# A change to a kernel

A Trainium2 kernel in raw Bass. Each change is traced through the code before it is run; then its result is given, and at the end why.

## The inputs

The reference program's inputs, by name, type and shape:

~~~text
L0_attn_data: float32 [2, 512, 512]
L0_attn_weight: float32 [512, 512]
L0_attn_mask: int32 [512, 512]
L0_ffn_w_gate: float32 [1376, 512]
L0_ffn_b_gate: float32 [1376]
L0_ffn_w_up: float32 [1376, 512]
L0_ffn_b_up: float32 [1376]
L0_ffn_w_down: float32 [512, 1376]
L0_ffn_b_down: float32 [512]
L1_attn_Wqkv: float32 [512, 384]
L1_attn_bqkv: float32 [384]
L1_attn_Wo: float32 [128, 512]
L1_attn_bo: float32 [512]
L1_ffn_w_gate: float32 [1376, 512]
L1_ffn_w_up: float32 [1376, 512]
L1_ffn_w_down: float32 [512, 1376]
~~~

## The kernel

This version passes the check below. Parts that the changes do not touch are left out, as marked.

~~~python
from contextlib import ExitStack
import concourse.bass as bass
from concourse import mybir
P = 128
D = 512
KC = D // P
SEQ = 512
TT = SEQ // P
NSTREAM = 2
INTER = 1376
NI = -(-INTER // P)
BLK = 32
EPS = 1e-5
QSCALE = 128.0
ATT_SCALE = 1.0 / float(P) ** 0.5
NPASS = 2 * NSTREAM
ALU = mybir.AluOpType
ACT = mybir.ActivationFunctionType
F32 = mybir.dt.float32
F32R = mybir.dt.float32r
BF16 = mybir.dt.bfloat16
I16 = mybir.dt.int16
I32 = mybir.dt.int32
AX = mybir.AxisListType.X
def build_two_layers(nc, x_in, w_mix, mask, ffn_gu, ffn_d, b_gate, b_up, b_down, w_qkv, b_qk, b_v,
                     w_o, b_o, identity, block_ones, out):
    with ExitStack() as ctx:
        def sb(name, shape, dt=F32):
            return ctx.enter_context(nc.sbuf_tensor(name, shape, dt))
        def sem(name):
            return ctx.enter_context(nc.semaphore(name))
# ... lines 32 to 52 left out
        stage = sb("stage", [P, KC, D])
        maskb = sb("maskb", [P, KC, D], I32)
# ... lines 55 to 60 left out
        qkv = sb("qkv", [P, 3, SEQ])
        qkv_hi = sb("qkv_hi", [P, 3, SEQ], F32R)
        qkv_lo = sb("qkv_lo", [P, 3, SEQ], F32R)
        prob = sb("prob", [P, TT, SEQ])
        out_mag = y
        out_sgn = prob[:].rearrange("p a b -> p (a b)").bitcast(BF16).rearrange("p (t b) -> p t b", t=TT)[:, :, 0:SEQ]
        ident = sb("ident", [P, P])
        ones_blk = sb("ones_blk", [P, P])
        blk_rows = sb("blk_rows", [P, KC * D // BLK])
        keep = sb("keep", [P, KC, D // BLK])
        bg = sb("bg", [P, NI])
        bu = sb("bu", [P, NI])
        bd = sb("bd", [P, D])
        bqk = sb("bqk", [P, 2])
        bv = sb("bv", [P, P])
        bo = sb("bo", [P, D])
        stats = sb("stats", [P, 2, TT, 6])
        mv = sb("mv", [P, 2, TT, 2])
        var_eps = sb("var_eps", [P, 2, TT])
        rstd = sb("rstd", [P, 2, TT])
        neg_mr = sb("neg_mr", [P, TT])
        neg_mr0 = sb("neg_mr0", [P, TT])
        minus_half = sb("minus_half", [P, TT])
        row_max = sb("row_max", [P, TT])
        neg_max = sb("neg_max", [P, TT])
        row_sum = sb("row_sum", [P, TT])
        inv_sum = sb("inv_sum", [P, TT])
        acc = ctx.enter_context(nc.psum_tensor("acc", [P, TT, D], F32))
        ring = ctx.enter_context(nc.psum_tensor("ring", [P, 4, 512], F32))
        x_loaded = [sem(f"x_loaded{t}") for t in range(NSTREAM * TT)]
        mask_loaded, mix_loaded, const_loaded, bias_loaded, attw_loaded = map(
            sem, ["mask_loaded", "mix_loaded", "const_loaded", "bias_loaded", "attw_loaded"])
        gu_loaded = [sem(f"gu_loaded{i}") for i in range(2)]
        d_loaded = [sem(f"d_loaded{i}") for i in range(2)]
        stored = sem("stored")
        in_stats, in_aggr, in_var, in_rstd = map(sem, ["in_stats", "in_aggr", "in_var", "in_rstd"])
        y_ready, transposed, xT_hi_ready, xT_lo_ready = map(
            sem, ["y_ready", "transposed", "xT_hi_ready", "xT_lo_ready"])
        acc_ready, z_ready, mag_ready, sgn_ready, out_mag_ready, out_sgn_ready, out_stats, out_aggr, out_var, out_rstd, out_nmr, u_ready, x_updated = map(
            sem, ["acc_ready", "z_ready", "mag_ready", "sgn_ready", "out_mag_ready", "out_sgn_ready", "out_stats", "out_aggr", "out_var", "out_rstd",
                  "out_nmr", "u_ready", "x_updated"])
        blk_summed, blk_spread, keep_ready, mix_hi_ready = map(
            sem, ["blk_summed", "blk_spread", "keep_ready", "mix_hi_ready"])
        mix_lo_ready = [sem(f"mix_lo_ready{k}") for k in range(KC)]
        masked = [sem(f"masked{k}") for k in range(KC)]
        wgu_hi_ready, wgu_lo_ready, wd_hi_ready, wd_lo_ready = map(
            sem, ["wgu_hi_ready", "wgu_lo_ready", "wd_hi_ready", "wd_lo_ready"])
        gate_ready, up_ready, down_done, silu_done, prod_ready, g_hi_ready, g_ready, trunc_step = map(
            sem, ["gate_ready", "up_ready", "down_done", "silu_done", "prod_ready", "g_hi_ready",
                  "g_ready", "trunc_step"])
        attw_hi_ready, attw_lo_ready = sem("attw_hi_ready"), sem("attw_lo_ready")
        qk_prod, qk_full, qk_hi_ready, qk_lo_ready = map(sem, ["qk_prod", "qk_full", "qk_hi_ready", "qk_lo_ready"])
        v_prod, v_full, v_hi_ready, v_lo_ready = map(sem, ["v_prod", "v_full", "v_hi_ready", "v_lo_ready"])
        scored, maxed, max_scaled, exp_done, sum_inverted, prob_ready = map(
            sem, ["scored", "maxed", "max_scaled", "exp_done", "sum_inverted", "prob_ready"])
        prob_transposed, pT_hi_ready, pT_lo_ready = map(
            sem, ["prob_transposed", "pT_hi_ready", "pT_lo_ready"])
        mixed, oT_hi_ready, oT_lo_ready = map(sem, ["mixed", "oT_hi_ready", "oT_lo_ready"])
        half_set, nmr0_ready, x_updated_last = map(sem, ["half_set", "nmr0_ready", "x_updated_last"])
        def f32(ap):
            return ap.bitcast(F32)
        def pass_bank(p):
            return (2 * NI * p) % 4
        def bank(r):
            return ring[:, r % 4, :]
        def tok(t):
            return slice(t * P, (t + 1) * P)
        def wait_acc_free(eng, n, t):
            if 1 <= n <= 6:
                eng.wait_ge(z_ready, 4 * (n - 1) + t + 1)
            elif n == 7:
                eng.wait_ge(out_sgn_ready, t // 2 + 1)
        def mask_weights(eng, k):
            return eng.tensor_tensor(f32(maskb[:, k]).rearrange("p (b c) -> p b c", c=BLK),
                                     stage[:, k].rearrange("p (b c) -> p b c", c=BLK),
                                     keep[:, k].unsqueeze(2).broadcast_to([P, D // BLK, BLK]), ALU.mult)
        def wait_down(eng, p, i, off=0):
            if i == 1 and p > 0:
                eng.wait_ge(acc_ready, 4 * (p + 1 if p <= NSTREAM else p + 3) + TT)
            elif i >= 2 or p > 0:
                eng.wait_ge(down_done, off + ((NI - 1) * p + max(i - 1, 0)))
        n_out = [1, 2, 5, 6]
        n_in = [3, 4, 7, None]
        block = ctx.enter_context(nc.Block())
        @block.sync
        def _(sp):
            for t in range(TT):
                sp.dma_start(x[:, t], x_in[t]).then_inc(x_loaded[t], 16)
            sp.dma_start(ident[:], identity).then_inc(const_loaded, 16)
            sp.dma_start(ones_blk[:], block_ones).then_inc(const_loaded, 16)
            sp.dma_start(maskb[:], mask).then_inc(mask_loaded, 16)
            sp.dma_start(stage[:], w_mix).then_inc(mix_loaded, 16)
            for t in range(TT, 2 * TT):
                sp.dma_start(x[:, t], x_in[t]).then_inc(x_loaded[t], 16)
            for i in range(2):
                sp.dma_start(raw_gu[:, i], ffn_gu[0, i]).then_inc(gu_loaded[i], 16)
                sp.dma_start(raw_d[:, i], ffn_d[0, i]).then_inc(d_loaded[i], 16)
            for dst, src in ((bg, b_gate), (bu, b_up), (bd, b_down), (bqk, b_qk), (bv, b_v), (bo, b_o)):
                sp.dma_start(dst[:], src).then_inc(bias_loaded, 16)
            for k in range(KC):
                sp.wait_ge(masked[k], 1)
            sp.dma_start(stage[:, 0:3].rearrange("p a b -> p (a b)"), w_qkv).then_inc(attw_loaded, 16)
            sp.dma_start(stage[:, 3], w_o).then_inc(attw_loaded, 16)
            def load_gu(layer, i, g, par):
                sp.wait_ge(wgu_lo_ready, g - 1)
                sp.dma_start(raw_gu[:, par], ffn_gu[layer, i]).then_inc(gu_loaded[par], 16)
            def load_d(layer, i, g, par):
                sp.wait_ge(wd_lo_ready, g - 1)
                sp.dma_start(raw_d[:, par], ffn_d[layer, i]).then_inc(d_loaded[par], 16)
            for p in range(NPASS):
                g0, layer = NI * p, p // NSTREAM
                def load(i):
                    if p > 0 or i >= 2:
                        load_d(layer, i, g0 + i, (g0 + i) % 2)
                    if i + 2 < NI:
                        load_gu(layer, i + 2, g0 + i + 2, (g0 + i) % 2)
                    elif p + 1 < NPASS:
                        load_gu((p + 1) // NSTREAM, i + 2 - NI, g0 + i + 2, (g0 + i) % 2)
                load(0)
                load(1)
                with sp.Fori(0, (NI - 5) // 2) as j:
                    for i in (2, 3):
                        load_d(layer, 2 * j + i, 2 * j + (g0 + i), (g0 + i) % 2)
                        load_gu(layer, 2 * j + (i + 2), 2 * j + (g0 + i + 2), (g0 + i) % 2)
                for i in range(NI - 3, NI):
                    load(i)
            for t in range(NSTREAM * TT):
                if TT <= t < TT + 2:
                    sp.wait_ge(x_updated_last, t - TT + 1)
                else:
                    sp.wait_ge(x_updated, 3 * NSTREAM * TT + t + 1 - (2 if t >= TT else 0))
                sp.dma_start(out[t], x[:, t]).then_inc(stored, 16)
            sp.wait_ge(stored, 16 * NSTREAM * TT)
        @block.gpsimd
        def _(pool):
            G = nc.gpsimd
            G.memset(minus_half[:], -0.5).then_inc(half_set, 1)
            pool.wait_ge(half_set, 1)
            def before(n):
                pool.wait_ge(in_var, n + 1)
                G.tensor_tensor(rstd[:, 0], var_eps[:, 0], minus_half[:], ALU.pow).then_inc(in_rstd, 1)
            def after(n):
                pool.wait_ge(out_var, n + 1)
                G.tensor_tensor(rstd[:, 1], var_eps[:, 1], minus_half[:], ALU.pow).then_inc(out_rstd, 1)
            def split_gu_lo(g, par):
                pool.wait_ge(wgu_hi_ready, g + 1)
                G.tensor_tensor(wgu_lo[:, par].rearrange("p a k m -> p (a k m)"), raw_gu[:, par],
                                f32(wgu_hi[:, par].rearrange("p a k m -> p (a k m)")),
# ... lines 209 to 238 left out
            def attention(s):
                n = 3 + s
                after(n)
                for t in range(TT):
                    pool.wait_ge(u_ready, 4 * n + t + 1)
                    x_t = x[:, 4 * (n % 2) + t]
                    G.tensor_tensor(x_t, x_t, z[:, t], ALU.add).then_inc(x_updated, 1)
                before(n + 2)
            before(0)
            for k in range(KC // 2, KC):
                pool.wait_ge(keep_ready, 1)
                pool.wait_ge(mix_loaded, 16)
                mask_weights(G, k).then_inc(masked[k], 1)
            for k in range(KC // 2, KC):
                pool.wait_ge(mix_hi_ready, k + 1)
                G.tensor_tensor(wide_lo[:, k], f32(maskb[:, k]), f32(wide_hi[:, k]), ALU.subtract).then_inc(mix_lo_ready[k], 1)
            before(1)
            for g in range(2):
# ... lines 257 to 273 left out
        def _(act):
            def split_gu_hi(g, par):
                act.wait_ge(gu_loaded[par], (g // 2 + 1) * 16 if isinstance(g, int) else g * 8 + (16 - 8 * par))
                src = raw_gu[:, par].rearrange("p (a b) -> p a b", a=2)
                nc.scalar.copy(wgu_hi[:, par].rearrange("p a k m -> p a (k m)"), src).then_inc(wgu_hi_ready, 1)
# ... lines 279 to 281 left out
            def xT_hi_tiles(n, r, tiles=range(TT)):
                s = n % 2
                for t in tiles:
                    act.wait_ge(transposed, 4 * n + t + 1)
                    nc.scalar.copy(xT_hi[:, s, :, tok(t)],
                                   bank(r + t).rearrange("p (k m) -> p k m", k=KC)).then_inc(xT_hi_ready, 1)
            def copy_result(n):
                for t in range(TT):
                    act.wait_ge(acc_ready, 4 * n + t + 1)
                    if n >= 1:
                        act.wait_ge(x_updated, 4 * (n - 1) + t + 1)
                    nc.scalar.copy(z[:, t], acc[:, t]).then_inc(z_ready, 1)
            def normalise(n, tiles=range(TT)):
                for t in tiles:
                    act.wait_ge(out_nmr, n + 1 + (t // 2 if n == 7 else 0))
                    nc.scalar.activation(z[:, t], z[:, t], ACT.Identity, bias=neg_mr[:, t:t + 1],
                                         scale=rstd[:, 1, t:t + 1]).then_inc(u_ready, 1)
# ... lines 299 to 358 left out
            def attention(s):
# ... lines 360 to 367 left out
                def exp(t):
                    m = 4 * s + t
                    act.wait_ge(max_scaled, m + 1)
                    if s:
                        act.wait_ge(prob_transposed, m - TT + 1)
                    nc.scalar.activation(prob[:, t], acc[:, t], ACT.Exp, bias=neg_max[:, t:t + 1],
                                         scale=ATT_SCALE, accum_out=row_sum[:, t:t + 1]).then_inc(exp_done, 1)
                def pT_hi(t):
                    act.wait_ge(prob_transposed, 4 * s + t + 1)
                    nc.scalar.copy(wide_hi[:, :, tok(t)],
                                   bank(r + 3 + t).rearrange("p (k m) -> p k m", k=KC)).then_inc(pT_hi_ready, 1)
                def oT_hi(h):
                    act.wait_ge(mixed, 2 * s + h + 1)
                    c = slice(h * SEQ // 2, (h + 1) * SEQ // 2)
                    nc.scalar.copy(qkv_hi[:, 0, c], bank(r + 3)[:, c]).then_inc(oT_hi_ready, 1)
                normalise(3 + s, (0, 1))
                exp(0)
                exp(1)
                exp(2)
                exp(3)
                pT_hi(0)
                act.wait_ge(v_full, s + 1)
                nc.scalar.copy(qkv_hi[:, 2], qkv[:, 2]).then_inc(v_hi_ready, 1)
                pT_hi(1)
                normalise(3 + s, (2, 3))
                pT_hi(2)
                oT_hi(0)
                pT_hi(3)
                oT_hi(1)
                xT_hi_tiles(5 + s, r)
            act.wait_ge(nmr0_ready, 1)
            for t in range(TT):
                nc.scalar.activation(y[:, t], x[:, t], ACT.Identity, bias=neg_mr0[:, t:t + 1],
                                     scale=rstd[:, 0, t:t + 1]).then_inc(y_ready, 1)
            for k in range(KC):
                xT_hi_tiles(0, 0, (k,))
                act.wait_ge(masked[k], 1)
                nc.scalar.copy(wide_hi[:, k], f32(maskb[:, k])).then_inc(mix_hi_ready, 1)
            xT_hi_tiles(1, 0)
            copy_result(0)
            for g in range(2):
                split_gu_hi(g, g)
            normalise(0)
            copy_result(1)
            xT_hi_tiles(2, 0)
            act.wait_ge(bias_loaded, 16 * 6)
            ffn(0)
            ffn(1)
# ... lines 416 to 421 left out
        @block.vector
        def _(dve):
            V = nc.vector
            def stats_before(n):
                s = n % 2
                for t in range(TT):
                    if n < 2:
                        dve.wait_ge(x_loaded[4 * s + t], 16)
                    else:
                        dve.wait_ge(x_updated, 4 * (n - 2) + t + 1)
                    V.bn_stats(stats[:, 0, t], x[:, 4 * s + t]).then_inc(in_stats, 1)
                for t in range(TT):
                    dve.wait_ge(in_stats, 4 * n + t + 1)
                    V.bn_aggr(mv[:, 0, t], stats[:, 0, t]).then_inc(in_aggr, 1)
                dve.wait_ge(in_aggr, 4 * n + TT)
                V.tensor_scalar(var_eps[:, 0], mv[:, 0, :, 1], EPS, None, ALU.add).then_inc(in_var, 1)
            def scale_before(n):
                dve.wait_ge(in_rstd, n + 1)
                for t in range(TT):
                    if n >= 1:
                        dve.wait_ge(transposed, 4 * (n - 1) + t + 1)
                    V.tensor_scalar(y[:, t], x[:, 4 * (n % 2) + t], mv[:, 0, t, 0:1], rstd[:, 0, t:t + 1],
                                    ALU.subtract, ALU.mult).then_inc(y_ready, 1)
            def xT_low(n, r, tiles=range(TT)):
                s = n % 2
                for t in tiles:
                    dve.wait_ge(xT_hi_ready, 4 * n + t + 1)
                    V.tensor_tensor(xT_lo[:, s, :, tok(t)], bank(r + t).rearrange("p (k m) -> p k m", k=KC),
                                    f32(xT_hi[:, s, :, tok(t)]), ALU.subtract).then_inc(xT_lo_ready, 1)
# ... lines 451 to 471 left out
            def result_stats(n, t):
                dve.wait_ge(z_ready, 4 * n + t + 1)
                V.bn_stats(stats[:, 1, t], z[:, t]).then_inc(out_stats, 1)
            def variances(n):
                for t in range(TT):
                    dve.wait_ge(out_stats, 4 * n + t + 1)
                    V.bn_aggr(mv[:, 1, t], stats[:, 1, t]).then_inc(out_aggr, 1)
                dve.wait_ge(out_aggr, 4 * n + TT)
                V.tensor_scalar(var_eps[:, 1], mv[:, 1, :, 1], EPS, None, ALU.add).then_inc(out_var, 1)
            def evacuate(n):
                if n >= 2:
                    for t in range(TT):
                        dve.wait_ge(acc_ready, 4 * n + t + 1)
                        V.tensor_tensor(z[:, t], acc[:, t], (bd if n < 4 else bo)[:], ALU.add).then_inc(z_ready, 1)
                for t in range(TT):
                    result_stats(n, t)
                variances(n)
            def shift_after(n):
                dve.wait_ge(out_rstd, n + 1)
                V.scalar_tensor_tensor(out=neg_mr[:], in0=mv[:, 1, :, 0], scalar=-1.0, in1=rstd[:, 1],
                                       op0=ALU.mult, op1=ALU.mult).then_inc(out_nmr, 1)
# ... lines 493 to 497 left out
            def trunc_count(n, h):
                return 4 * (2 * NI + 2 + h) if n == 7 else 4 * (NI + 2 * h)
            def pass_trunc_count(p, i):
                return 4 * i if p == 2 else 4 * (NI + i + (2 if i >= 1 else 1))
# ... lines 502 to 559 left out
            def attention(s):
                r, c = pass_bank(2), 3 + s
                def softmax_max(t):
                    m = 4 * s + t
                    q = slice(t, t + 1)
                    dve.wait_ge(scored, m + 1)
                    V.reduce_max(row_max[:, q], acc[:, t], AX).then_inc(maxed, 1)
                    dve.wait_ge(maxed, m + 1)
                    V.tensor_scalar(neg_max[:, q], row_max[:, q], -ATT_SCALE, None, ALU.mult).then_inc(max_scaled, 1)
                def softmax_scale(t):
                    m = 4 * s + t
                    q = slice(t, t + 1)
                    dve.wait_ge(exp_done, m + 1)
                    V.reciprocal(inv_sum[:, q], row_sum[:, q]).then_inc(sum_inverted, 1)
                    dve.wait_ge(sum_inverted, m + 1)
                    V.tensor_scalar(prob[:, t], prob[:, t], inv_sum[:, q], None, ALU.mult).then_inc(prob_ready, 1)
                def pT_low(t):
                    dve.wait_ge(pT_hi_ready, 4 * s + t + 1)
                    V.tensor_tensor(wide_lo[:, :, tok(t)], bank(r + 3 + t).rearrange("p (k m) -> p k m", k=KC),
                                    f32(wide_hi[:, :, tok(t)]), ALU.subtract).then_inc(pT_lo_ready, 1)
                def oT_low(h):
                    dve.wait_ge(oT_hi_ready, 2 * s + h + 1)
                    q = slice(h * SEQ // 2, (h + 1) * SEQ // 2)
                    V.tensor_tensor(qkv_lo[:, 0, q], bank(r + 3)[:, q], f32(qkv_hi[:, 0, q]),
                                    ALU.subtract).then_inc(oT_lo_ready, 1)
                evacuate(c)
                for q, a in enumerate((1, 0)):
                    dve.wait_ge(qk_hi_ready, 2 * s + q + 1)
                    V.tensor_tensor(qkv_lo[:, a], qkv[:, a], f32(qkv_hi[:, a]), ALU.subtract).then_inc(qk_lo_ready, 1)
                shift_after(c)
                softmax_max(0)
                softmax_max(1)
                softmax_scale(0)
                softmax_max(2)
                softmax_scale(1)
                softmax_max(3)
                softmax_scale(2)
                dve.wait_ge(v_prod, s + 1)
                V.tensor_tensor(qkv[:, 2].rearrange("p (t d) -> p t d", t=TT),
                                bank(r + 2).rearrange("p (t d) -> p t d", t=TT),
                                bv[:].unsqueeze(1).broadcast_to([P, TT, P]), ALU.add).then_inc(v_full, 1)
                softmax_scale(3)
                pT_low(0)
                dve.wait_ge(v_hi_ready, s + 1)
                V.tensor_tensor(qkv_lo[:, 2], qkv[:, 2], f32(qkv_hi[:, 2]), ALU.subtract).then_inc(v_lo_ready, 1)
                pT_low(1)
                pT_low(2)
                stats_before(c + 2)
                oT_low(0)
                pT_low(3)
                scale_before(c + 2)
                oT_low(1)
                xT_low(c + 2, r)
            stats_before(0)
            dve.wait_ge(in_rstd, 1)
            V.scalar_tensor_tensor(out=neg_mr0[:], in0=mv[:, 0, :, 0], scalar=-1.0, in1=rstd[:, 0],
                                   op0=ALU.mult, op1=ALU.mult).then_inc(nmr0_ready, 1)
            dve.wait_ge(mask_loaded, 16)
            V.reduce_sum(blk_rows[:], maskb[:].rearrange("p k (b c) -> p (k b) c", c=BLK), AX).then_inc(blk_summed, 1)
            dve.wait_ge(blk_spread, 1)
            V.tensor_scalar(keep[:].rearrange("p k b -> p (k b)"), acc[:, 0, 0:KC * D // BLK], 0.0, None,
                            ALU.is_gt).then_inc(keep_ready, 1)
            dve.wait_ge(keep_ready, 1)
            dve.wait_ge(mix_loaded, 16)
            for k in range(KC // 2):
                mask_weights(V, k).then_inc(masked[k], 1)
            xT_low(0, 0, (0,))
            for k in range(KC // 2):
                dve.wait_ge(mix_hi_ready, k + 1)
                V.tensor_tensor(wide_lo[:, k], f32(maskb[:, k]), f32(wide_hi[:, k]), ALU.subtract).then_inc(mix_lo_ready[k], 1)
                xT_low(0, 0, (k + 1,))
            xT_low(0, 0, (3,))
            stats_before(1)
            scale_before(1)
            xT_low(1, 0)
# ... lines 635 to 667 left out
        def _(pe):
            def product(dst, w, m, start, stop):
                terms = [(a, b) for a, b in ((w[0], m[0]), (w[0], m[1]), (w[1], m[0])) if a is not None and b is not None]
                for q, (a, b) in enumerate(terms):
                    ins = nc.tensor.matmul(dst, a, b, start=start and q == 0, stop=stop and q == len(terms) - 1)
                return ins
            def transposes(n, r, free=None):
                for t in range(TT):
                    m = 4 * n + t
                    pe.wait_ge(y_ready, m + 1)
                    if free:
                        free(t)
                    for k in range(KC):
                        ins = nc.tensor.transpose(bank(r + t)[:, tok(k)], y[:, t, tok(k)], ident[:])
                    ins.then_inc(transposed, 1)
            def linear(n, w_hi, w_lo, before_last=None):
                s = n % 2
                for k in range(KC):
                    if n == 0:
                        pe.wait_ge(mix_lo_ready[k], 1)
                    if k == KC - 1 and before_last is not None:
                        before_last()
                    for t in range(TT):
                        if k == 0:
                            pe.wait_ge(xT_lo_ready, 4 * n + t + 1)
                            wait_acc_free(pe, n, t)
                        ins = product(acc[:, t], (xT_hi[:, s, k, tok(t)], xT_lo[:, s, k, tok(t)]),
                                      (w_hi[:, k], w_lo[:, k]), k == 0, k == KC - 1)
                        if k == KC - 1:
                            ins.then_inc(acc_ready, 1)
            def gate_up(s, g, par, b, ring_used=True):
                pe.wait_ge(wgu_lo_ready, g + 1)
                for a, (used, ready) in enumerate(((silu_done, gate_ready), (prod_ready, up_ready))):
                    if ring_used:
# ... lines 702 to 722 left out
                def gu(i, j=0, used=True):
                    gate_up(s, 2 * j + (g0 + i) if not isinstance(j, int) else g0 + i, (g0 + i) % 2, r0 + 2 * i, used)
# ... lines 725 to 737 left out
                    def free(t):
                        g = g0 + NI - 2 + t // 2
                        pe.wait_ge(silu_done if t % 2 == 0 else prod_ready, g + 1)
                    transposes(n_in[p], r0 + 2 * NI, free)
                dn(NI - 1, stop=True)
            def attention(s):
                r, n = pass_bank(2), 4 + s
                def v_tile(t):
                    for k in range(KC):
                        ins = product(bank(r + 2)[:, tok(t)], (xT_hi[:, s, k, tok(t)], xT_lo[:, s, k, tok(t)]),
                                      (wqkv_hi[:, k, tok(2)], wqkv_lo[:, k, tok(2)]), k == 0, k == KC - 1)
                    return ins
                def prob_transpose(t):
                    m = 4 * s + t
                    pe.wait_ge(prob_ready, m + 1)
                    for k in range(KC):
                        ins = nc.tensor.transpose(bank(r + 3 + t)[:, tok(k)], prob[:, t, tok(k)], ident[:])
                    ins.then_inc(prob_transposed, 1)
                def mix(h):
                    q = slice(h * SEQ // 2, (h + 1) * SEQ // 2)
                    pe.wait_ge(pT_lo_ready, 4 * s + 2 * h + 2)
                    for k in range(KC):
                        ins = product(bank(r + 3)[:, q], (qkv_hi[:, 2, tok(k)], qkv_lo[:, 2, tok(k)]),
                                      (wide_hi[:, k, q], wide_lo[:, k, q]), k == 0, k == KC - 1)
                    ins.then_inc(mixed, 1)
                def project(t):
                    pe.wait_ge(oT_lo_ready, 2 * s + t // 2 + 1)
                    product(acc[:, t], (qkv_hi[:, 0, tok(t)], qkv_lo[:, 0, tok(t)]),
                            (wo_hi[:], wo_lo[:]), True, True).then_inc(acc_ready, 1)
                pe.wait_ge(xT_lo_ready, 4 * n + TT)
                pe.wait_ge(attw_lo_ready, 2)
                for q, a in enumerate((1, 0)):
                    for k in range(KC):
                        ins = product(bank(r + q), (wqkv_hi[:, k, tok(a)], wqkv_lo[:, k, tok(a)]),
                                      (xT_hi[:, s, k], xT_lo[:, s, k]), k == 0, k == KC - 1)
                    ins.then_inc(qk_prod, 1)
                v_tile(0)
                v_tile(1)
                pe.wait_ge(qk_lo_ready, 2 * s + 2)
                for t in range(TT):
                    wait_acc_free(pe, n, t)
                    product(acc[:, t], (qkv_hi[:, 0, tok(t)], qkv_lo[:, 0, tok(t)]),
                            (qkv_hi[:, 1], qkv_lo[:, 1]), True, True).then_inc(scored, 1)
                v_tile(2)
                v_tile(3).then_inc(v_prod, 1)
                prob_transpose(0)
                prob_transpose(1)
                prob_transpose(2)
                pe.wait_ge(v_lo_ready, s + 1)
                mix(0)
                prob_transpose(3)
                project(0)
                project(1)
                mix(1)
                def free(t):
                    if t == 3:
                        pe.wait_ge(oT_lo_ready, 2 * s + 2)
                transposes(n + 1, r, free)
                project(2)
                project(3)
            pe.wait_ge(const_loaded, 32)
            transposes(0, 0)
            pe.wait_ge(blk_summed, 1)
            nc.tensor.matmul(acc[:, 0, 0:KC * D // BLK], ones_blk[:], blk_rows[:], start=True, stop=True).then_inc(blk_spread, 1)
            pe.wait_ge(keep_ready, 1)
            linear(0, wide_hi, wide_lo, lambda: transposes(1, 0))
            linear(1, wide_hi, wide_lo)
            pe.wait_ge(xT_lo_ready, 8)
            transposes(2, 0)
            ffn(0)
# ... lines 808 to 812 left out
def kernel(L0_attn_data, L0_attn_weight, L0_attn_mask, L0_ffn_w_gate, L0_ffn_b_gate, L0_ffn_w_up, L0_ffn_b_up,
# ... lines 814 to 818 left out
    def chunked(w):
        return np.asarray(w).reshape(KC, P, -1).transpose(1, 0, 2)
# ... lines 821 to 823 left out
    def by_feature(w):
        return padded(w).reshape(NI, P, KC, P).transpose(0, 3, 2, 1)
    def columns(b):
        return padded(b).reshape(NI, P).T
    def rows(b):
        b = np.asarray(b)
        return np.broadcast_to(b, (P, b.size))
# ... lines 831 to 852 left out
    args = [nc.dram_tensor(k, a.shape, mybir.dt.from_np(a.dtype), kind="ExternalInput").ap()
            for k, a in arrays.items()]
    args.append(nc.dram_tensor("out_dram", (NSTREAM * TT, P, D), F32, kind="ExternalOutput").ap())
# ... lines 856 to 859 left out
~~~

## The check

Each version is built for the chip and then run in the instruction-level simulator with its race detector on. The run must end, and the outputs must be finite and agree with the reference within bounds. A version can fail by a data race, a semaphore race, a deadlock, NaN or inf, wrong values, a read of memory that it has not written, or a refusal by the build. The simulator fills memory that was never written with NaN and refuses most reads of bytes that still belong to an earlier tile.

## Change 1, to the kernel above

~~~diff
--- before.py
+++ after.py
@@ -66,7 +66,7 @@
         out_sgn = prob[:].rearrange("p a b -> p (a b)").bitcast(BF16).rearrange("p (t b) -> p t b", t=TT)[:, :, 0:SEQ]
         ident = sb("ident", [P, P])
         ones_blk = sb("ones_blk", [P, P])
-        blk_rows = sb("blk_rows", [P, KC * D // BLK])
+        blk_rows = sb("blk_rows", [P, KC, D // BLK])
         keep = sb("keep", [P, KC, D // BLK])
         bg = sb("bg", [P, NI])
         bu = sb("bu", [P, NI])
@@ -79,17 +79,19 @@
         var_eps = sb("var_eps", [P, 2, TT])
         rstd = sb("rstd", [P, 2, TT])
         neg_mr = sb("neg_mr", [P, TT])
-        neg_mr0 = sb("neg_mr0", [P, TT])
+        neg_mr0 = sb("neg_mr0", [P, 2])
         minus_half = sb("minus_half", [P, TT])
         row_max = sb("row_max", [P, TT])
         neg_max = sb("neg_max", [P, TT])
         row_sum = sb("row_sum", [P, TT])
-        inv_sum = sb("inv_sum", [P, TT])
+        inv_sum = sb("inv_sum", [P, NSTREAM, TT])
         acc = ctx.enter_context(nc.psum_tensor("acc", [P, TT, D], F32))
         ring = ctx.enter_context(nc.psum_tensor("ring", [P, 4, 512], F32))
         x_loaded = [sem(f"x_loaded{t}") for t in range(NSTREAM * TT)]
-        mask_loaded, mix_loaded, const_loaded, bias_loaded, attw_loaded = map(
-            sem, ["mask_loaded", "mix_loaded", "const_loaded", "bias_loaded", "attw_loaded"])
+        mask_loaded = [sem(f"mask_loaded{k}") for k in range(KC)]
+        mix_loaded = [sem(f"mix_loaded{k}") for k in range(KC)]
+        ident_loaded, ones_loaded, bias_loaded, attw_loaded = map(
+            sem, ["ident_loaded", "ones_loaded", "bias_loaded", "attw_loaded"])
         gu_loaded = [sem(f"gu_loaded{i}") for i in range(2)]
         d_loaded = [sem(f"d_loaded{i}") for i in range(2)]
         stored = sem("stored")
@@ -99,10 +101,9 @@
         acc_ready, z_ready, mag_ready, sgn_ready, out_mag_ready, out_sgn_ready, out_stats, out_aggr, out_var, out_rstd, out_nmr, u_ready, x_updated = map(
             sem, ["acc_ready", "z_ready", "mag_ready", "sgn_ready", "out_mag_ready", "out_sgn_ready", "out_stats", "out_aggr", "out_var", "out_rstd",
                   "out_nmr", "u_ready", "x_updated"])
-        blk_summed, blk_spread, keep_ready, mix_hi_ready = map(
-            sem, ["blk_summed", "blk_spread", "keep_ready", "mix_hi_ready"])
+        blk_summed, blk_spread, keep_ready, masked, mix_hi_ready = map(
+            sem, ["blk_summed", "blk_spread", "keep_ready", "masked", "mix_hi_ready"])
         mix_lo_ready = [sem(f"mix_lo_ready{k}") for k in range(KC)]
-        masked = [sem(f"masked{k}") for k in range(KC)]
         wgu_hi_ready, wgu_lo_ready, wd_hi_ready, wd_lo_ready = map(
             sem, ["wgu_hi_ready", "wgu_lo_ready", "wd_hi_ready", "wd_lo_ready"])
         gate_ready, up_ready, down_done, silu_done, prod_ready, g_hi_ready, g_ready, trunc_step = map(
@@ -111,8 +112,8 @@
         attw_hi_ready, attw_lo_ready = sem("attw_hi_ready"), sem("attw_lo_ready")
         qk_prod, qk_full, qk_hi_ready, qk_lo_ready = map(sem, ["qk_prod", "qk_full", "qk_hi_ready", "qk_lo_ready"])
         v_prod, v_full, v_hi_ready, v_lo_ready = map(sem, ["v_prod", "v_full", "v_hi_ready", "v_lo_ready"])
-        scored, maxed, max_scaled, exp_done, sum_inverted, prob_ready = map(
-            sem, ["scored", "maxed", "max_scaled", "exp_done", "sum_inverted", "prob_ready"])
+        scored, maxed, max_scaled, exp_done, sum_inverted = map(
+            sem, ["scored", "maxed", "max_scaled", "exp_done", "sum_inverted"])
         prob_transposed, pT_hi_ready, pT_lo_ready = map(
             sem, ["prob_transposed", "pT_hi_ready", "pT_lo_ready"])
         mixed, oT_hi_ready, oT_lo_ready = map(sem, ["mixed", "oT_hi_ready", "oT_lo_ready"])
@@ -130,10 +131,6 @@
                 eng.wait_ge(z_ready, 4 * (n - 1) + t + 1)
             elif n == 7:
                 eng.wait_ge(out_sgn_ready, t // 2 + 1)
-        def mask_weights(eng, k):
-            return eng.tensor_tensor(f32(maskb[:, k]).rearrange("p (b c) -> p b c", c=BLK),
-                                     stage[:, k].rearrange("p (b c) -> p b c", c=BLK),
-                                     keep[:, k].unsqueeze(2).broadcast_to([P, D // BLK, BLK]), ALU.mult)
         def wait_down(eng, p, i, off=0):
             if i == 1 and p > 0:
                 eng.wait_ge(acc_ready, 4 * (p + 1 if p <= NSTREAM else p + 3) + TT)
@@ -146,19 +143,24 @@
         def _(sp):
             for t in range(TT):
                 sp.dma_start(x[:, t], x_in[t]).then_inc(x_loaded[t], 16)
-            sp.dma_start(ident[:], identity).then_inc(const_loaded, 16)
-            sp.dma_start(ones_blk[:], block_ones).then_inc(const_loaded, 16)
-            sp.dma_start(maskb[:], mask).then_inc(mask_loaded, 16)
-            sp.dma_start(stage[:], w_mix).then_inc(mix_loaded, 16)
+                if t == 1:
+                    sp.dma_start(ident[:], identity).then_inc(ident_loaded, 16)
+            sp.dma_start(ones_blk[:], block_ones).then_inc(ones_loaded, 16)
+            sp.dma_start(maskb[:, 0], mask[:, 0]).then_inc(mask_loaded[0], 16)
+            sp.dma_start(stage[:, 0], w_mix[:, 0]).then_inc(mix_loaded[0], 16)
+            for k in range(1, KC):
+                sp.dma_start(maskb[:, k], mask[:, k]).then_inc(mask_loaded[k], 16)
+            for k in range(1, KC):
+                sp.dma_start(stage[:, k], w_mix[:, k]).then_inc(mix_loaded[k], 16)
             for t in range(TT, 2 * TT):
                 sp.dma_start(x[:, t], x_in[t]).then_inc(x_loaded[t], 16)
             for i in range(2):
                 sp.dma_start(raw_gu[:, i], ffn_gu[0, i]).then_inc(gu_loaded[i], 16)
+            for i in range(2):
                 sp.dma_start(raw_d[:, i], ffn_d[0, i]).then_inc(d_loaded[i], 16)
             for dst, src in ((bg, b_gate), (bu, b_up), (bd, b_down), (bqk, b_qk), (bv, b_v), (bo, b_o)):
                 sp.dma_start(dst[:], src).then_inc(bias_loaded, 16)
-            for k in range(KC):
-                sp.wait_ge(masked[k], 1)
+            sp.wait_ge(masked, KC)
             sp.dma_start(stage[:, 0:3].rearrange("p a b -> p (a b)"), w_qkv).then_inc(attw_loaded, 16)
             sp.dma_start(stage[:, 3], w_o).then_inc(attw_loaded, 16)
             def load_gu(layer, i, g, par):
@@ -197,7 +199,7 @@
             G.memset(minus_half[:], -0.5).then_inc(half_set, 1)
             pool.wait_ge(half_set, 1)
             def before(n):
-                pool.wait_ge(in_var, n + 1)
+                pool.wait_ge(in_var, n + 2)
                 G.tensor_tensor(rstd[:, 0], var_eps[:, 0], minus_half[:], ALU.pow).then_inc(in_rstd, 1)
             def after(n):
                 pool.wait_ge(out_var, n + 1)
@@ -244,11 +246,16 @@
                     x_t = x[:, 4 * (n % 2) + t]
                     G.tensor_tensor(x_t, x_t, z[:, t], ALU.add).then_inc(x_updated, 1)
                 before(n + 2)
-            before(0)
-            for k in range(KC // 2, KC):
-                pool.wait_ge(keep_ready, 1)
-                pool.wait_ge(mix_loaded, 16)
-                mask_weights(G, k).then_inc(masked[k], 1)
+            for h in range(2):
+                q = slice(2 * h, 2 * h + 2)
+                pool.wait_ge(in_var, h + 1)
+                G.tensor_tensor(rstd[:, 0, q], var_eps[:, 0, q], minus_half[:, q], ALU.pow).then_inc(in_rstd, 1)
+            for k in range(KC):
+                pool.wait_ge(keep_ready, k + 1)
+                pool.wait_ge(mix_loaded[k], 16)
+                G.tensor_tensor(f32(maskb[:, k]).rearrange("p (b c) -> p b c", c=BLK),
+                                stage[:, k].rearrange("p (b c) -> p b c", c=BLK),
+                                keep[:, k].unsqueeze(2).broadcast_to([P, D // BLK, BLK]), ALU.mult).then_inc(masked, 1)
             for k in range(KC // 2, KC):
                 pool.wait_ge(mix_hi_ready, k + 1)
                 G.tensor_tensor(wide_lo[:, k], f32(maskb[:, k]), f32(wide_hi[:, k]), ALU.subtract).then_inc(mix_lo_ready[k], 1)
@@ -379,34 +386,36 @@
                 def oT_hi(h):
                     act.wait_ge(mixed, 2 * s + h + 1)
                     c = slice(h * SEQ // 2, (h + 1) * SEQ // 2)
-                    nc.scalar.copy(qkv_hi[:, 0, c], bank(r + 3)[:, c]).then_inc(oT_hi_ready, 1)
+                    nc.scalar.copy(qkv_hi[:, 0, c], bank(r + 3 - h)[:, c]).then_inc(oT_hi_ready, 1)
+                def v_hi(h):
+                    act.wait_ge(v_full, 2 * s + h + 1)
+                    c = slice(h * SEQ // 2, (h + 1) * SEQ // 2)
+                    nc.scalar.copy(qkv_hi[:, 2, c], qkv[:, 2, c]).then_inc(v_hi_ready, 1)
                 normalise(3 + s, (0, 1))
-                exp(0)
-                exp(1)
-                exp(2)
-                exp(3)
+                v_hi(0)
+                normalise(3 + s, (2, 3))
+                for t in range(TT):
+                    exp(t)
                 pT_hi(0)
-                act.wait_ge(v_full, s + 1)
-                nc.scalar.copy(qkv_hi[:, 2], qkv[:, 2]).then_inc(v_hi_ready, 1)
-                pT_hi(1)
-                normalise(3 + s, (2, 3))
-                pT_hi(2)
+                v_hi(1)
+                for t in range(1, TT):
+                    pT_hi(t)
                 oT_hi(0)
-                pT_hi(3)
                 oT_hi(1)
                 xT_hi_tiles(5 + s, r)
             act.wait_ge(nmr0_ready, 1)
-            for t in range(TT):
+            for t in range(2):
                 nc.scalar.activation(y[:, t], x[:, t], ACT.Identity, bias=neg_mr0[:, t:t + 1],
                                      scale=rstd[:, 0, t:t + 1]).then_inc(y_ready, 1)
             for k in range(KC):
-                xT_hi_tiles(0, 0, (k,))
-                act.wait_ge(masked[k], 1)
+                act.wait_ge(masked, k + 1)
                 nc.scalar.copy(wide_hi[:, k], f32(maskb[:, k])).then_inc(mix_hi_ready, 1)
+                if k < 2:
+                    xT_hi_tiles(0, 0, (2 * k, 2 * k + 1))
+            for g in range(2):
+                split_gu_hi(g, g)
             xT_hi_tiles(1, 0)
             copy_result(0)
-            for g in range(2):
-                split_gu_hi(g, g)
             normalise(0)
             copy_result(1)
             xT_hi_tiles(2, 0)
@@ -422,21 +431,23 @@
         @block.vector
         def _(dve):
             V = nc.vector
-            def stats_before(n):
+            def stats_before(n, tiles=range(TT)):
                 s = n % 2
-                for t in range(TT):
+                for t in tiles:
                     if n < 2:
                         dve.wait_ge(x_loaded[4 * s + t], 16)
                     else:
                         dve.wait_ge(x_updated, 4 * (n - 2) + t + 1)
                     V.bn_stats(stats[:, 0, t], x[:, 4 * s + t]).then_inc(in_stats, 1)
+                if tiles[-1] != TT - 1:
+                    return
                 for t in range(TT):
                     dve.wait_ge(in_stats, 4 * n + t + 1)
                     V.bn_aggr(mv[:, 0, t], stats[:, 0, t]).then_inc(in_aggr, 1)
                 dve.wait_ge(in_aggr, 4 * n + TT)
                 V.tensor_scalar(var_eps[:, 0], mv[:, 0, :, 1], EPS, None, ALU.add).then_inc(in_var, 1)
             def scale_before(n):
-                dve.wait_ge(in_rstd, n + 1)
+                dve.wait_ge(in_rstd, n + 2)
                 for t in range(TT):
                     if n >= 1:
                         dve.wait_ge(transposed, 4 * (n - 1) + t + 1)
@@ -482,7 +493,12 @@
                 if n >= 2:
                     for t in range(TT):
                         dve.wait_ge(acc_ready, 4 * n + t + 1)
-                        V.tensor_tensor(z[:, t], acc[:, t], (bd if n < 4 else bo)[:], ALU.add).then_inc(z_ready, 1)
+                        if n in (4, 5):
+                            dve.wait_ge(sum_inverted, n - 3)
+                            V.scalar_tensor_tensor(out=z[:, t], in0=acc[:, t], scalar=inv_sum[:, n - 4, t:t + 1],
+                                                   in1=bo[:], op0=ALU.mult, op1=ALU.add).then_inc(z_ready, 1)
+                        else:
+                            V.tensor_tensor(z[:, t], acc[:, t], bd[:], ALU.add).then_inc(z_ready, 1)
                 for t in range(TT):
                     result_stats(n, t)
                 variances(n)
@@ -566,13 +582,16 @@
                     V.reduce_max(row_max[:, q], acc[:, t], AX).then_inc(maxed, 1)
                     dve.wait_ge(maxed, m + 1)
                     V.tensor_scalar(neg_max[:, q], row_max[:, q], -ATT_SCALE, None, ALU.mult).then_inc(max_scaled, 1)
-                def softmax_scale(t):
-                    m = 4 * s + t
-                    q = slice(t, t + 1)
-                    dve.wait_ge(exp_done, m + 1)
-                    V.reciprocal(inv_sum[:, q], row_sum[:, q]).then_inc(sum_inverted, 1)
-                    dve.wait_ge(sum_inverted, m + 1)
-                    V.tensor_scalar(prob[:, t], prob[:, t], inv_sum[:, q], None, ALU.mult).then_inc(prob_ready, 1)
+                def v_bias(h):
+                    c, t = slice(h * SEQ // 2, (h + 1) * SEQ // 2), TT // 2
+                    dve.wait_ge(v_prod, 2 * s + h + 1)
+                    V.tensor_tensor(qkv[:, 2, c].rearrange("p (t d) -> p t d", t=t),
+                                    bank(r + 2)[:, c].rearrange("p (t d) -> p t d", t=t),
+                                    bv[:].unsqueeze(1).broadcast_to([P, t, P]), ALU.add).then_inc(v_full, 1)
+                def v_low(h):
+                    c = slice(h * SEQ // 2, (h + 1) * SEQ // 2)
+                    dve.wait_ge(v_hi_ready, 2 * s + h + 1)
+                    V.tensor_tensor(qkv_lo[:, 2, c], qkv[:, 2, c], f32(qkv_hi[:, 2, c]), ALU.subtract).then_inc(v_lo_ready, 1)
                 def pT_low(t):
                     dve.wait_ge(pT_hi_ready, 4 * s + t + 1)
                     V.tensor_tensor(wide_lo[:, :, tok(t)], bank(r + 3 + t).rearrange("p (k m) -> p k m", k=KC),
@@ -580,55 +599,79 @@
                 def oT_low(h):
                     dve.wait_ge(oT_hi_ready, 2 * s + h + 1)
                     q = slice(h * SEQ // 2, (h + 1) * SEQ // 2)
-                    V.tensor_tensor(qkv_lo[:, 0, q], bank(r + 3)[:, q], f32(qkv_hi[:, 0, q]),
+                    V.tensor_tensor(qkv_lo[:, 0, q], bank(r + 3 - h)[:, q], f32(qkv_hi[:, 0, q]),
                                     ALU.subtract).then_inc(oT_lo_ready, 1)
-                evacuate(c)
-                for q, a in enumerate((1, 0)):
+                def qk_low(q):
+                    a = 1 - q
                     dve.wait_ge(qk_hi_ready, 2 * s + q + 1)
                     V.tensor_tensor(qkv_lo[:, a], qkv[:, a], f32(qkv_hi[:, a]), ALU.subtract).then_inc(qk_lo_ready, 1)
+                evacuate(c)
+                qk_low(0)
                 shift_after(c)
-                softmax_max(0)
-                softmax_max(1)
-                softmax_scale(0)
-                softmax_max(2)
-                softmax_scale(1)
-                softmax_max(3)
-                softmax_scale(2)
-                dve.wait_ge(v_prod, s + 1)
-                V.tensor_tensor(qkv[:, 2].rearrange("p (t d) -> p t d", t=TT),
-                                bank(r + 2).rearrange("p (t d) -> p t d", t=TT),
-                                bv[:].unsqueeze(1).broadcast_to([P, TT, P]), ALU.add).then_inc(v_full, 1)
-                softmax_scale(3)
+                qk_low(1)
+                v_bias(0)
+                v_low(0)
+                for t in range(TT):
+                    softmax_max(t)
+                stats_before(c + 2, (0, 1))
+                v_bias(1)
                 pT_low(0)
-                dve.wait_ge(v_hi_ready, s + 1)
-                V.tensor_tensor(qkv_lo[:, 2], qkv[:, 2], f32(qkv_hi[:, 2]), ALU.subtract).then_inc(v_lo_ready, 1)
+                v_low(1)
                 pT_low(1)
+                dve.wait_ge(exp_done, 4 * s + TT)
+                V.reciprocal(inv_sum[:, s], row_sum[:]).then_inc(sum_inverted, 1)
                 pT_low(2)
-                stats_before(c + 2)
+                pT_low(3)
+                stats_before(c + 2, (2, 3))
                 oT_low(0)
-                pT_low(3)
                 scale_before(c + 2)
                 oT_low(1)
                 xT_low(c + 2, r)
-            stats_before(0)
-            dve.wait_ge(in_rstd, 1)
-            V.scalar_tensor_tensor(out=neg_mr0[:], in0=mv[:, 0, :, 0], scalar=-1.0, in1=rstd[:, 0],
-                                   op0=ALU.mult, op1=ALU.mult).then_inc(nmr0_ready, 1)
-            dve.wait_ge(mask_loaded, 16)
-            V.reduce_sum(blk_rows[:], maskb[:].rearrange("p k (b c) -> p (k b) c", c=BLK), AX).then_inc(blk_summed, 1)
-            dve.wait_ge(blk_spread, 1)
-            V.tensor_scalar(keep[:].rearrange("p k b -> p (k b)"), acc[:, 0, 0:KC * D // BLK], 0.0, None,
-                            ALU.is_gt).then_inc(keep_ready, 1)
-            dve.wait_ge(keep_ready, 1)
-            dve.wait_ge(mix_loaded, 16)
-            for k in range(KC // 2):
-                mask_weights(V, k).then_inc(masked[k], 1)
-            xT_low(0, 0, (0,))
-            for k in range(KC // 2):
+            def stats_first(h):
+                q = slice(2 * h, 2 * h + 2)
+                for t in (2 * h, 2 * h + 1):
+                    dve.wait_ge(in_stats, t + 1)
+                    V.bn_aggr(mv[:, 0, t], stats[:, 0, t]).then_inc(in_aggr, 1)
+                dve.wait_ge(in_aggr, 2 * h + 2)
+                V.tensor_scalar(var_eps[:, 0, q], mv[:, 0, q, 1], EPS, None, ALU.add).then_inc(in_var, 1)
+            def bn_first(t):
+                dve.wait_ge(x_loaded[t], 16)
+                V.bn_stats(stats[:, 0, t], x[:, t]).then_inc(in_stats, 1)
+            def sum_blocks(k):
+                dve.wait_ge(mask_loaded[k], 16)
+                V.reduce_sum(blk_rows[:, k], maskb[:, k].rearrange("p (b c) -> p b c", c=BLK), AX).then_inc(blk_summed, 1)
+            def keep_blocks(k):
+                dve.wait_ge(blk_spread, k + 1)
+                V.tensor_scalar(keep[:, k], acc[:, k, 0:D // BLK], 0.0, None, ALU.is_gt).then_inc(keep_ready, 1)
+            def mix_low(k):
                 dve.wait_ge(mix_hi_ready, k + 1)
                 V.tensor_tensor(wide_lo[:, k], f32(maskb[:, k]), f32(wide_hi[:, k]), ALU.subtract).then_inc(mix_lo_ready[k], 1)
-                xT_low(0, 0, (k + 1,))
-            xT_low(0, 0, (3,))
+            bn_first(0)
+            bn_first(1)
+            stats_first(0)
+            bn_first(2)
+            dve.wait_ge(in_rstd, 1)
+            V.scalar_tensor_tensor(out=neg_mr0[:], in0=mv[:, 0, 0:2, 0], scalar=-1.0, in1=rstd[:, 0, 0:2],
+                                   op0=ALU.mult, op1=ALU.mult).then_inc(nmr0_ready, 1)
+            bn_first(3)
+            stats_first(1)
+            sum_blocks(0)
+            sum_blocks(1)
+            keep_blocks(0)
+            dve.wait_ge(in_rstd, 2)
+            for t in (2, 3):
+                dve.wait_ge(y_ready, 2)
+                V.tensor_scalar(y[:, t], x[:, t], mv[:, 0, t, 0:1], rstd[:, 0, t:t + 1],
+                                ALU.subtract, ALU.mult).then_inc(y_ready, 1)
+            sum_blocks(2)
+            keep_blocks(1)
+            sum_blocks(3)
+            mix_low(0)
+            keep_blocks(2)
+            keep_blocks(3)
+            xT_low(0, 0, (0, 1))
+            mix_low(1)
+            xT_low(0, 0, (2, 3))
             stats_before(1)
             scale_before(1)
             xT_low(1, 0)
@@ -671,8 +714,8 @@
                 for q, (a, b) in enumerate(terms):
                     ins = nc.tensor.matmul(dst, a, b, start=start and q == 0, stop=stop and q == len(terms) - 1)
                 return ins
-            def transposes(n, r, free=None):
-                for t in range(TT):
+            def transposes(n, r, free=None, tiles=range(TT)):
+                for t in tiles:
                     m = 4 * n + t
                     pe.wait_ge(y_ready, m + 1)
                     if free:
@@ -690,6 +733,8 @@
                     for t in range(TT):
                         if k == 0:
                             pe.wait_ge(xT_lo_ready, 4 * n + t + 1)
+                            if n == 0:
+                                pe.wait_ge(keep_ready, t + 1)
                             wait_acc_free(pe, n, t)
                         ins = product(acc[:, t], (xT_hi[:, s, k, tok(t)], xT_lo[:, s, k, tok(t)]),
                                       (w_hi[:, k], w_lo[:, k]), k == 0, k == KC - 1)
@@ -748,8 +793,7 @@
                                       (wqkv_hi[:, k, tok(2)], wqkv_lo[:, k, tok(2)]), k == 0, k == KC - 1)
                     return ins
                 def prob_transpose(t):
-                    m = 4 * s + t
-                    pe.wait_ge(prob_ready, m + 1)
+                    pe.wait_ge(exp_done, 4 * s + t + 1)
                     for k in range(KC):
                         ins = nc.tensor.transpose(bank(r + 3 + t)[:, tok(k)], prob[:, t, tok(k)], ident[:])
                     ins.then_inc(prob_transposed, 1)
@@ -757,7 +801,7 @@
                     q = slice(h * SEQ // 2, (h + 1) * SEQ // 2)
                     pe.wait_ge(pT_lo_ready, 4 * s + 2 * h + 2)
                     for k in range(KC):
-                        ins = product(bank(r + 3)[:, q], (qkv_hi[:, 2, tok(k)], qkv_lo[:, 2, tok(k)]),
+                        ins = product(bank(r + 3 - h)[:, q], (qkv_hi[:, 2, tok(k)], qkv_lo[:, 2, tok(k)]),
                                       (wide_hi[:, k, q], wide_lo[:, k, q]), k == 0, k == KC - 1)
                     ins.then_inc(mixed, 1)
                 def project(t):
@@ -772,34 +816,42 @@
                                       (xT_hi[:, s, k], xT_lo[:, s, k]), k == 0, k == KC - 1)
                     ins.then_inc(qk_prod, 1)
                 v_tile(0)
-                v_tile(1)
+                v_tile(1).then_inc(v_prod, 1)
                 pe.wait_ge(qk_lo_ready, 2 * s + 2)
                 for t in range(TT):
                     wait_acc_free(pe, n, t)
                     product(acc[:, t], (qkv_hi[:, 0, tok(t)], qkv_lo[:, 0, tok(t)]),
                             (qkv_hi[:, 1], qkv_lo[:, 1]), True, True).then_inc(scored, 1)
+                pe.wait_ge(v_full, 2 * s + 1)
                 v_tile(2)
                 v_tile(3).then_inc(v_prod, 1)
                 prob_transpose(0)
                 prob_transpose(1)
                 prob_transpose(2)
-                pe.wait_ge(v_lo_ready, s + 1)
+                pe.wait_ge(v_full, 2 * s + 2)
+                prob_transpose(3)
+                pe.wait_ge(v_lo_ready, 2 * s + 2)
                 mix(0)
-                prob_transpose(3)
+                mix(1)
                 project(0)
                 project(1)
-                mix(1)
                 def free(t):
-                    if t == 3:
-                        pe.wait_ge(oT_lo_ready, 2 * s + 2)
+                    if t >= 2:
+                        pe.wait_ge(oT_lo_ready, 2 * s + 4 - t)
                 transposes(n + 1, r, free)
                 project(2)
                 project(3)
-            pe.wait_ge(const_loaded, 32)
-            transposes(0, 0)
-            pe.wait_ge(blk_summed, 1)
-            nc.tensor.matmul(acc[:, 0, 0:KC * D // BLK], ones_blk[:], blk_rows[:], start=True, stop=True).then_inc(blk_spread, 1)
-            pe.wait_ge(keep_ready, 1)
+            def spread_blocks(k):
+                pe.wait_ge(blk_summed, k + 1)
+                nc.tensor.matmul(acc[:, k, 0:D // BLK], ones_blk[:], blk_rows[:, k], start=True, stop=True).then_inc(blk_spread, 1)
+            pe.wait_ge(ident_loaded, 16)
+            transposes(0, 0, tiles=(0, 1))
+            pe.wait_ge(ones_loaded, 16)
+            spread_blocks(0)
+            spread_blocks(1)
+            transposes(0, 0, tiles=(2, 3))
+            spread_blocks(2)
+            spread_blocks(3)
             linear(0, wide_hi, wide_lo, lambda: transposes(1, 0))
             linear(1, wide_hi, wide_lo)
             pe.wait_ge(xT_lo_ready, 8)
~~~

### Trace

1. Hunks in order.
- `blk_rows` becomes [P, KC, 16]; `neg_mr0` [P, 2]; `inv_sum` [P, 2, 4].
- `mask_loaded` and `mix_loaded` become one semaphore per k. `const_loaded` splits into `ident_loaded` and `ones_loaded`. `masked` becomes one counter. `prob_ready` and `mask_weights` are removed.
- SP: loads per k; waits `masked >= KC`.
- Pool: `before` waits `in_var >= n + 2`; the first `rstd` is made in two halves; all four mask products run on Pool.
- ACT: `oT_hi` reads `bank(r + 3 - h)`; new `v_hi(h)`; attention reordered; the prologue normalises only tiles 0 and 1.
- DVE: `stats_before` takes tiles; `scale_before` waits `n + 2`; `evacuate` scales by `inv_sum` for n = 4, 5; new `v_bias`, `v_low`, `qk_low`; one reciprocal; new prologue.
- PE: `transposes` takes tiles; `linear(0)` waits `keep_ready`; `prob_transpose` waits `exp_done`; `mix(h)` writes `bank(r + 3 - h)`; new waits on `v_full`; new `free`; `spread_blocks(k)` writes `acc[:, k]`.

2. Prologue counts. `stats_first(0)` and `stats_first(1)` raise `in_var` to 2, and `stats_before(n)` makes it n + 2. Pool's halves raise `in_rstd` to 2, and `before(n)` makes it n + 2. Both new waits match. `in_stats` and `in_aggr` still total 4 for n = 0.

3. `y_ready` now has two producers: ACT for tiles 0 and 1, DVE for tiles 2 and 3. Can the counts mix? DVE has `dve.wait_ge(y_ready, 2)` before each of its increments, so values 1 and 2 are ACT's and values 3 and 4 are DVE's. `neg_mr0` reads `mv[:, 0, 0:2, 0]` and `rstd[:, 0, 0:2]` after `in_rstd >= 1`, which follows `in_var >= 1` and `in_aggr >= 2`. The second half writes other columns.

4. Prologue cycle? PE order: T(0,1), spread 0, spread 1, T(2,3), spread 2, spread 3. DVE order: sum 0, sum 1, keep 0, y tiles 2 and 3, sum 2, keep 1, sum 3, `mix_low(0)`, keep 2, keep 3.
- `mix_low(0)` needs ACT's copy 0, which needs `masked >= 1`, which needs keep 0; already issued.
- keep 2 needs spread 2, after T(2,3), whose y tiles were issued earlier.
- ACT's k = 2, 3 need `masked` 3 and 4, after keep 2 and keep 3, which wait on nothing from those ACT steps.
No cycle forms.

5. Prologue memory. Spread k writes bank k of `acc`; keep k reads it after `blk_spread`, and `linear(0)` overwrites `acc[:, t]` only after `keep_ready >= t + 1`. Pool overwrites `maskb[:, k]` after `keep_ready >= k + 1`, which chains back to `sum_blocks(k)`. `masked` has one producer, and SP's `masked >= 4` covers all four reads of `stage`. `mix_low(k)` waits on `mix_hi_ready`, which follows `masked`.

6. Meaning of `evacuate`'s n. PE's `attention(s)` uses n = 4 + s and its four `project` calls raise `acc_ready` to 4n + 4, after linear 0, 1 and ffn 0, 1 gave n = 0 to 3. The old line used `bo` for n >= 4. The new line uses `bo` for n in (4, 5) and `bd` otherwise. DVE's `attention` calls `evacuate(3 + s)`, so n = 3 and 4; the other calls are left out. `wait_acc_free` shows `z_ready` counts for n − 1 = 0 to 5 only, so no n = 6 passes through this branch by the printed counts. `sum_inverted >= n - 3` is 1 for n = 4, raised by DVE itself in `attention(0)`, and 2 for n = 5. Scaling rows of `acc[:, t]` (tokens on partitions) by `inv_sum[:, s, t]` before adding `bo` equals normalising `prob`. One PSUM input, one SBUF input and an SBUF pointer scalar, all from partition 0: legal.

7. Banks. r = (2·11·2) % 4 = 0. K and Q use ring banks 0 and 1, V uses bank 2, `prob_transpose(t)` uses banks 3, 0, 1, 2, `mix(0)` bank 3, `mix(1)` bank 2.
- `v_bias(0)` reads bank 2 after `v_prod >= 2s + 1`; between lie only score matmuls into `acc`, and `v_tile(2)` waits `v_full >= 2s + 1`.
- `v_tile(2)` begins with `start`. The Trainium skill, "PSUM — Partial Sum Buffer", states that this clears the written-bits of the bank, not its data, and columns 0:256 are already read.
- `prob_transpose(3)` writes bank 2 after `v_full >= 2s + 2`.
- `mix(0)` waits `pT_lo_ready >= 4s + 2`, covering both readers of bank 3. `mix(1)` waits 4s + 4, covering bank 2.
- ACT reading bank 3 in `oT_hi(0)` overlaps only PE's writes to bank 2.
- `free(2)` waits 2s + 2 (bank 2, `oT_low(1)`); `free(3)` waits 2s + 1 (bank 3). Banks 0 and 1 were released by 4s + 4.

8. Attention cycle? ACT's `v_hi(0)` needs `v_bias(0)`, after `qk_low(1)`, whose `qk_hi` copies sit in left-out lines ahead of `normalise`. `v_bias(0)` needs only `v_tile(1)`. `softmax_max` needs scores, which need `qk_lo_ready`. `stats_before(c + 2, (0, 1))` waits `x_updated >= 4c + t + 1`, fed by `normalise(c, (0, 1))`, early on ACT. `v_bias(1)` needs `v_tile(3)`; `pT_low(0)` needs `pT_hi(0)`, after `exp(3)` and `prob_transpose(0)`. `oT_low(1)` follows `scale_before`, which waits `transposed` of set c + 1, already done, and Pool's `before`. Every wait is met.

9. Removed waits: `acc`. `project(t)` overwrites `acc[:, t]` after `oT_lo_ready`, hence after `mix(0)`. `mix(0)` needs `v_lo_ready >= 2s + 2`, from `v_low(1)`, which waits for `v_hi(1)`, and PE itself passed `exp_done >= 4s + 4` in `prob_transpose(3)`. All reads of the scores are finished.

10. `row_sum`. The reciprocal reads it after `exp_done >= 4s + 4`. For s = 1, `exp(t)` rewrites `row_sum[:, t]` after `max_scaled >= 5 + t`. Does that chain hold the s = 0 reciprocal's completion? `evacuate(4)` has `dve.wait_ge(sum_inverted, 1)` before `softmax_max` of s = 1, which closes it. `neg_max` for s = 1 is rewritten after DVE's wait on `exp_done >= 4`.

11. `qkv[:, 2]` halves across streams. `v_bias(h)` at s = 1 overwrites what `v_hi(h)` and `v_low(h)` read at s = 0. It follows `v_prod` from PE, which earlier waited `v_lo_ready >= 2`. `v_hi(0)` at s = 1 overwrites `qkv_hi[:, 2]`, read by both `mix` calls at s = 0; ACT waited `mixed >= 2` in `oT_hi(1)`. DVE's `v_low` is chained through `v_hi_ready`.

12. `wide_hi` and `prob`. `pT_hi(t)` at s = 1 follows ACT's wait on `mixed >= 2`. `exp` at s = 1 keeps its `prob_transposed` wait. `scale_before` rewrites `y` behind its unchanged `transposed` wait. Unnormalised probabilities lie in [0, 1], so values stay finite.

13. Split `stats_before`. The first call writes `stats[:, 0, 0:2]` and returns; the earlier `bn_aggr` reads were waited through `in_aggr`. The second call aggregates all four with waits 4n + 1 to 4n + 4. Any use of the renamed semaphores in left-out lines cannot be checked.

14. Forecast. No printed access is unordered, no wait cycle forms and the counts agree. The riskiest new access is the reuse of ring bank 2 by V, `prob_transpose(3)` and `mix(1)`, closed by `pe.wait_ge(v_full, 2 * s + 2)`, `pT_lo_ready >= 4s + 4` and `free(2)`. The version is expected to pass.

Verdict before the run: it passes the check (chance of passing: 80 in 100).

### Result

The version passed the check.

## Why change 1 passed

A near version failed with a data race:

~~~text
PsumBankConflict: PSUM bank conflict (core 0): Activation READ(ring) and the earlier PE WRITE(ring) both use PSUM bank 7, partitions 0-31, and nothing orders them: the earlier instruction is PE instruction #1096 and engine Activation is only synchronized with PE instructions through #1084.
Prior Instruction I-3188 :  PE Matmult out=[dt.float32@ring_set+1792:[[2048, 128], [1, 256]]] in=[dt.float32r@wide_hi_set+1792:[[2048, 128], [1, 256]], dt.float32r@qkv_lo_set+1408:[[1536, 128], [1, 128]]] start_tensor_calc=False stop_tensor_calc=True tile_size=(128, 128) tile_position=(0, 0)  update:S[mixed]++1
[cut]
~~~

From that version to this one:

~~~diff
--- before.py
+++ after.py
@@ -387,5 +387,5 @@
                     act.wait_ge(mixed, 2 * s + h + 1)
                     c = slice(h * SEQ // 2, (h + 1) * SEQ // 2)
-                    nc.scalar.copy(qkv_hi[:, 0, c], bank(r + 3)[:, c]).then_inc(oT_hi_ready, 1)
+                    nc.scalar.copy(qkv_hi[:, 0, c], bank(r + 3 - h)[:, c]).then_inc(oT_hi_ready, 1)
                 def v_hi(h):
                     act.wait_ge(v_full, 2 * s + h + 1)
@@ -600,5 +600,5 @@
                     dve.wait_ge(oT_hi_ready, 2 * s + h + 1)
                     q = slice(h * SEQ // 2, (h + 1) * SEQ // 2)
-                    V.tensor_tensor(qkv_lo[:, 0, q], bank(r + 3)[:, q], f32(qkv_hi[:, 0, q]),
+                    V.tensor_tensor(qkv_lo[:, 0, q], bank(r + 3 - h)[:, q], f32(qkv_hi[:, 0, q]),
                                     ALU.subtract).then_inc(oT_lo_ready, 1)
                 def qk_low(q):
@@ -802,5 +802,5 @@
                     pe.wait_ge(pT_lo_ready, 4 * s + 2 * h + 2)
                     for k in range(KC):
-                        ins = product(bank(r + 3)[:, q], (qkv_hi[:, 2, tok(k)], qkv_lo[:, 2, tok(k)]),
+                        ins = product(bank(r + 3 - h)[:, q], (qkv_hi[:, 2, tok(k)], qkv_lo[:, 2, tok(k)]),
                                       (wide_hi[:, k, q], wide_lo[:, k, q]), k == 0, k == KC - 1)
                     ins.then_inc(mixed, 1)
@@ -837,6 +837,6 @@
                 project(1)
                 def free(t):
-                    if t == 3:
-                        pe.wait_ge(oT_lo_ready, 2 * s + 2)
+                    if t >= 2:
+                        pe.wait_ge(oT_lo_ready, 2 * s + 4 - t)
                 transposes(n + 1, r, free)
                 project(2)
~~~

The weakest place is the PE order `mix(0)`, `mix(1)`, now back to back. `oT_hi(0)` waits only for `mixed >= 2 * s + 1`, so ACT can read the first half while PE writes the second. `bank(r + 3 - h)` separates them: with r = 0, ring bank 3 and ring bank 2.

The Trainium skill, "PSUM — Partial Sum Buffer", gives the rule: two engines in one bank and quadrant collide even on disjoint columns. The message applies the same rule.

The near version put both halves in `bank(r + 3)`. I-3188 writes `ring_set+1792` = 3·512 + 256 and increments `mixed`: the last matmul of `mix(1)`. From #1084 to #1096 lie 12 instructions, the 4 × 3 matmuls of `mix(1)`, so ACT had seen only `mix(0)`; the reader is `oT_hi(0)`, since `pT_hi(0)` is finished before `mix(0)` starts and `oT_hi(1)` waits for `mix(1)`.

The original kernel also shared that bank, but `project(0)` stood before `mix(1)`, and its `oT_lo_ready` wait followed both reads of the first half.

Bank 2 now has new neighbours. `pT_lo_ready >= 4 * s + 2 * h + 2` holds `mix(1)` until the transposed tile 3 is read. `pe.wait_ge(oT_lo_ready, 2 * s + 4 - t)` at t = 2 holds the next transpose until `oT_low(1)` finishes. On a chip: not run.

The trace in hindsight. Step 7 decided it: it mapped `mix(0)` to bank 3 and `mix(1)` to bank 2, found that `oT_hi(0)` meets only PE writes to bank 2, and counted `free(2)` = 2s + 2 and `free(3)` = 2s + 1 correctly. Step 6 rested on left-out lines for the `acc_ready` counts of `ffn` and the other `evacuate` calls; step 8 for the place of the `qk_hi` copies. The pass settles both for the simulator, along with step 13's doubt about renamed semaphores. The trace did not note that removing `project(0)` from between the two `mix` calls is what made the bank split necessary.

To carry over. When a reorder puts two matmul groups back to back, check whether an instruction that used to stand between them carried the wait for the first group's readers. If so, confirm that the second group writes a different PSUM bank or quadrant, or still waits for the first group's readers, since disjoint columns of one bank and quadrant still collide.
